# Score and exponential stages of the first attention block re-cut from head pairs to single heads, with their place in the stage timeline

A Trainium2 kernel in raw Bass, reviewed for correctness before it was run.

## The reference

~~~python
import numpy as np
import jax
import jax.numpy as jnp
def _softmax(x, axis=-1):
    return jax.nn.softmax(x, axis=axis)
def _gelu(x):
    return jax.nn.gelu(x, approximate=True)
def _silu(x):
    return jax.nn.silu(x)
def _sigmoid(x):
    return jax.nn.sigmoid(x)
def _layernorm(x, axis=-1, eps=1e-05):
    m = jnp.mean(x, axis=axis, keepdims=True)
    v = jnp.var(x, axis=axis, keepdims=True)
    return (x - m) / jnp.sqrt(v + eps)
def _scatter_add(tgt, idx, src, axis=0):
    return tgt.at[idx].add(src)
def _segment_sum(src, seg, n):
    return jax.ops.segment_sum(src, seg, n)
kernel_name = 'mk_conv_attn_hybrid_d2_conv_nchw128_r2_a4537f'
def setup_inputs(seed: int=0):
    np.random.seed(seed)
    _w = jnp.asarray
    def _rec_inputs():
        import jax
        import jax.numpy as jnp
        _gk = jax.random.key(seed)
        x = -0.0005207 + 1.001 * jax.random.normal(jax.random.fold_in(_gk, 1), (4, 64, 32, 32), jnp.float32)
        return x
    x = _rec_inputs()
    def _L0_conv_setup():
        import jax, jax.numpy as jnp
        import numpy as np
        B, C, H, W = (4, 64, 32, 32)
        HEADS = 4
        HD = C // HEADS
        HIDDEN = 2 * C
        EPS = 1e-05
        def layernorm(x, w, b):
            mu = jnp.mean(x, axis=-1, keepdims=True)
            var = jnp.mean(jnp.square(x - mu), axis=-1, keepdims=True)
            return (x - mu) * jax.lax.rsqrt(var + EPS) * w + b
        key = jax.random.key(seed)
        ks = jax.random.split(key, 8)
        s = 0.02
        return {'x': jax.random.normal(ks[0], (B, C, H, W), dtype=jnp.float32), 'ln1_w': jnp.ones((C,), jnp.float32), 'ln1_b': jnp.zeros((C,), jnp.float32), 'qkv_w': jax.random.normal(ks[1], (3 * C, C), jnp.float32) * s, 'proj_w': jax.random.normal(ks[2], (C, C), jnp.float32) * s, 'proj_b': jnp.zeros((C,), jnp.float32), 'ln2_w': jnp.ones((C,), jnp.float32), 'ln2_b': jnp.zeros((C,), jnp.float32), 'fc1_w': jax.random.normal(ks[3], (HIDDEN, C), jnp.float32) * s, 'fc1_b': jnp.zeros((HIDDEN,), jnp.float32), 'fc2_w': jax.random.normal(ks[4], (C, HIDDEN), jnp.float32) * s, 'fc2_b': jnp.zeros((C,), jnp.float32)}
    _L0_conv_all = _L0_conv_setup()
    _L0_conv_in = {k: v for k, v in _L0_conv_all.items() if k in ('ln1_w', 'ln1_b', 'qkv_w', 'proj_w', 'proj_b', 'ln2_w', 'ln2_b', 'fc1_w', 'fc1_b', 'fc2_w', 'fc2_b')}
    del _L0_conv_all
    def _L1_attn_setup():
        import jax, jax.numpy as jnp
        import numpy as np
        EMB, HEADS, K = (64, 8, 32)
        key = jax.random.key(seed)
        ks = jax.random.split(key, 6)
        b, t, e, h = (2, 1024, EMB, HEADS)
        s = 1.0 / np.sqrt(e).astype(np.float32)
        x = jax.random.normal(ks[0], (b, t, e), jnp.float32)
        Wq = jax.random.normal(ks[1], (e * h, e), jnp.float32) * s
        Wk = jax.random.normal(ks[2], (e * h, e), jnp.float32) * s
        Wv = jax.random.normal(ks[3], (e * h, e), jnp.float32) * s
        Wu = jax.random.normal(ks[4], (e, h * e), jnp.float32) * (1.0 / np.sqrt(h * e).astype(np.float32))
        bu = jnp.zeros((e,), jnp.float32)
        return {'x': x, 'Wq': Wq, 'Wk': Wk, 'Wv': Wv, 'Wu': Wu, 'bu': bu}
    _L1_attn_all = _L1_attn_setup()
    _L1_attn_in = {k: v for k, v in _L1_attn_all.items() if k in ('Wq', 'Wk', 'Wv', 'Wu', 'bu')}
    del _L1_attn_all
    def _L1_ffn_setup():
        import jax, jax.numpy as jnp
        import numpy as np
        BN_EPS = 1e-05
        key = jax.random.key(seed)
        k1, k2, k3 = jax.random.split(key, 3)
        B, T, I, H = (32, 1024, 64, 64)
        x = jax.random.normal(k1, (B, T, I), dtype=jnp.float32)
        W = jax.random.normal(k2, (H, I), dtype=jnp.float32) * (1.0 / np.sqrt(I))
        V = jnp.linalg.qr(jax.random.normal(k3, (H, H), dtype=jnp.float32))[0]
        gamma = jnp.ones((H,), dtype=jnp.float32)
        beta = jnp.zeros((H,), dtype=jnp.float32)
        return {'x': x, 'W': W, 'V': V, 'gamma': gamma, 'beta': beta}
    _L1_ffn_all = _L1_ffn_setup()
    _L1_ffn_in = {k: v for k, v in _L1_ffn_all.items() if k in ('W', 'V', 'gamma', 'beta')}
    del _L1_ffn_all
    return {'x': x, 'L0_conv_ln1_w': _L0_conv_in['ln1_w'], 'L0_conv_ln1_b': _L0_conv_in['ln1_b'], 'L0_conv_qkv_w': _L0_conv_in['qkv_w'], 'L0_conv_proj_w': _L0_conv_in['proj_w'], 'L0_conv_proj_b': _L0_conv_in['proj_b'], 'L0_conv_ln2_w': _L0_conv_in['ln2_w'], 'L0_conv_ln2_b': _L0_conv_in['ln2_b'], 'L0_conv_fc1_w': _L0_conv_in['fc1_w'], 'L0_conv_fc1_b': _L0_conv_in['fc1_b'], 'L0_conv_fc2_w': _L0_conv_in['fc2_w'], 'L0_conv_fc2_b': _L0_conv_in['fc2_b'], 'L1_attn_Wq': _L1_attn_in['Wq'], 'L1_attn_Wk': _L1_attn_in['Wk'], 'L1_attn_Wv': _L1_attn_in['Wv'], 'L1_attn_Wu': _L1_attn_in['Wu'], 'L1_attn_bu': _L1_attn_in['bu'], 'L1_ffn_W': _L1_ffn_in['W'], 'L1_ffn_V': _L1_ffn_in['V'], 'L1_ffn_gamma': _L1_ffn_in['gamma'], 'L1_ffn_beta': _L1_ffn_in['beta']}
def reference(x, L0_conv_ln1_w, L0_conv_ln1_b, L0_conv_qkv_w, L0_conv_proj_w, L0_conv_proj_b, L0_conv_ln2_w, L0_conv_ln2_b, L0_conv_fc1_w, L0_conv_fc1_b, L0_conv_fc2_w, L0_conv_fc2_b, L1_attn_Wq, L1_attn_Wk, L1_attn_Wv, L1_attn_Wu, L1_attn_bu, L1_ffn_W, L1_ffn_V, L1_ffn_gamma, L1_ffn_beta):
    import jax
    import jax.numpy as jnp
    def _L0_conv_ref(x, ln1_w, ln1_b, qkv_w, proj_w, proj_b, ln2_w, ln2_b, fc1_w, fc1_b, fc2_w, fc2_b):
        import jax, jax.numpy as jnp
        import numpy as np
        B, C, H, W = (4, 64, 32, 32)
        HEADS = 4
        HD = C // HEADS
        HIDDEN = 2 * C
        EPS = 1e-05
        def layernorm(x, w, b):
            mu = jnp.mean(x, axis=-1, keepdims=True)
            var = jnp.mean(jnp.square(x - mu), axis=-1, keepdims=True)
            return (x - mu) * jax.lax.rsqrt(var + EPS) * w + b
        b, c, h, w = x.shape
        n = h * w
        x_ln = layernorm(jnp.transpose(x, (0, 2, 3, 1)), ln1_w, ln1_b)
        qkv = jnp.einsum('bhwc,oc->bohw', x_ln, qkv_w)
        q, k, v = jnp.split(qkv, 3, axis=1)
        q = q.reshape(b, HEADS, HD, n)
        k = k.reshape(b, HEADS, HD, n)
        v = v.reshape(b, HEADS, HD, n)
        scale = 1.0 / jnp.sqrt(jnp.float32(HD))
        scores = jnp.einsum('bhdn,bhdm->bhnm', q, k) * scale
        attn = jax.nn.softmax(scores, axis=-1)
        out = jnp.einsum('bhnm,bhdm->bhdn', attn, v)
        out = out.reshape(b, c, h, w)
        out = jnp.einsum('bchw,oc->bohw', out, proj_w) + proj_b[None, :, None, None]
        x = x + out
        x_ln2 = layernorm(jnp.transpose(x, (0, 2, 3, 1)), ln2_w, ln2_b)
        x_flat = x_ln2.reshape(b, n, c)
        hdn = jax.nn.gelu(jnp.einsum('bnc,oc->bno', x_flat, fc1_w) + fc1_b, approximate=False)
        x_mlp = jnp.einsum('bno,co->bnc', hdn, fc2_w) + fc2_b
        x_mlp = jnp.transpose(x_mlp.reshape(b, h, w, c), (0, 3, 1, 2))
        return x + x_mlp
    def _L1_attn_ref(x, Wq, Wk, Wv, Wu, bu):
        import jax, jax.numpy as jnp
        import numpy as np
        EMB, HEADS, K = (64, 8, 32)
        b, t, e = x.shape
        h, k = (HEADS, K)
        tp = t + k - 1
        scale = e ** 0.25
        xp = jnp.pad(x, ((0, 0), (k - 1, 0), (0, 0)))
        q = (x @ Wq.T).reshape(b, t, h, e) / scale
        kk = (xp @ Wk.T).reshape(b, tp, h, e) / scale
        v = (xp @ Wv.T).reshape(b, tp, h, e)
        idx = jnp.arange(t)[:, None] + jnp.arange(k)[None, :]
        kw = kk[:, idx]
        vw = v[:, idx]
        dot = jnp.einsum('bthe,btkhe->bthk', q, kw)
        attn = jax.nn.softmax(dot, axis=-1)
        out = jnp.einsum('bthk,btkhe->bthe', attn, vw)
        out = out.reshape(b, t, h * e)
        return out @ Wu.T + bu
    def _L1_ffn_ref(x, W, V, gamma, beta):
        import jax, jax.numpy as jnp
        import numpy as np
        BN_EPS = 1e-05
        B, T, H = (x.shape[0], x.shape[1], W.shape[0])
        Wx = jnp.einsum('bti,hi->bth', x, W)
        flat = Wx.reshape(B * T, H)
        mean = jnp.mean(flat, axis=0)
        var = jnp.var(flat, axis=0)
        Wx = ((flat - mean) * jax.lax.rsqrt(var + BN_EPS) * gamma + beta).reshape(B, T, H)
        Vt = V.T
        def step(yt, wx_t):
            yt = jax.nn.sigmoid(wx_t + yt @ Vt)
            return (yt, yt)
        y0 = jnp.zeros((B, H), dtype=Wx.dtype)
        _, ys = jax.lax.scan(step, y0, jnp.swapaxes(Wx, 0, 1))
        return jnp.swapaxes(ys, 0, 1)
    def _gn(v, G=32, eps=1e-05):
        B_, C_, H_, W_ = v.shape
        g = v.reshape(B_, G, C_ // G, H_, W_)
        m = jnp.mean(g, axis=(2, 3, 4), keepdims=True)
        s = jnp.var(g, axis=(2, 3, 4), keepdims=True)
        return ((g - m) / jnp.sqrt(s + eps)).reshape(v.shape)
    def _ln_c(v, eps=1e-06):
        m = jnp.mean(v, axis=1, keepdims=True)
        s = jnp.var(v, axis=1, keepdims=True)
        return (v - m) / jnp.sqrt(s + eps)
    def _ln_t(v, eps=1e-05):
        m = jnp.mean(v, axis=-1, keepdims=True)
        s = jnp.var(v, axis=-1, keepdims=True)
        return (v - m) / jnp.sqrt(s + eps)
    def _to_tokens(v):
        B_, C_, H_, W_ = v.shape
        return v.reshape(B_, C_, H_ * W_).transpose(0, 2, 1)
    def _from_tokens(t, like):
        B_, C_, H_, W_ = like.shape
        return t.transpose(0, 2, 1).reshape(B_, C_, H_, W_)
    x = _L0_conv_ref(x, L0_conv_ln1_w, L0_conv_ln1_b, L0_conv_qkv_w, L0_conv_proj_w, L0_conv_proj_b, L0_conv_ln2_w, L0_conv_ln2_b, L0_conv_fc1_w, L0_conv_fc1_b, L0_conv_fc2_w, L0_conv_fc2_b)
    t = _to_tokens(x)
    t = t + _L1_attn_ref(_ln_t(t), L1_attn_Wq, L1_attn_Wk, L1_attn_Wv, L1_attn_Wu, L1_attn_bu)
    t = t + _L1_ffn_ref(_ln_t(t), L1_ffn_W, L1_ffn_V, L1_ffn_gamma, L1_ffn_beta)
    x = _from_tokens(t, x)
    return x
_drawn_inputs = setup_inputs
def setup_inputs(seed=0):
    import zlib
    import numpy as np
    out = dict(_drawn_inputs(seed))
    spreads = {'L0_conv_ln1_w': (1.0, 0.6),
     'L0_conv_ln1_b': (0.0, 0.8),
     'L0_conv_proj_b': (0.0, 0.1),
     'L0_conv_ln2_w': (1.0, 0.6),
     'L0_conv_ln2_b': (0.0, 2.0),
     'L0_conv_fc1_b': (0.0, 0.57),
     'L0_conv_fc2_b': (0.0, 0.1),
     'L1_attn_bu': (0.0, 0.1),
     'L1_ffn_gamma': (1.0, 0.6),
     'L1_ffn_beta': (0.0, 0.507)}
    factors = {'L0_conv_qkv_w': 8.0, 'L0_conv_proj_w': 8.0, 'L0_conv_fc1_w': 3.204}
    for name, (base, spread) in spreads.items():
        noise = np.random.default_rng([zlib.crc32(name.encode()), seed]).standard_normal(out[name].shape)
        drawn = base * np.exp(spread * noise) if base else spread * noise
        out[name] = jnp.asarray(drawn.astype(out[name].dtype))
    for name, factor in factors.items():
        out[name] = (out[name] * factor).astype(out[name].dtype)
    return out
~~~

## The kernel before

This version passed the check below.

Parts that the change does not touch are left out, as marked.

~~~python
from contextlib import ExitStack
import concourse.bass as bass
from concourse import mybir
F32 = mybir.dt.float32
BF16 = mybir.dt.bfloat16
I32 = mybir.dt.int32
ALU = mybir.AluOpType
ACT = mybir.ActivationFunctionType
AX_X = mybir.AxisListType.X
P = 128
B, C, N = 4, 64, 1024
HALF = N // 2
H0 = 4
HD = C // H0
HP = P // H0
KT = N // P
PARTS = 3
RUNS = (((0, 2), (1, 1), (2, 0)), ((0, 1), (1, 0)), ((0, 0),))
TERMS = sum(len(r) for r in RUNS)
KQ = TERMS * HD
QT = KT // 2
ROWS = H0 * QT
PIECES = ROWS * 2
UNITS = KT * 2
H1 = 8
W = 32
TQ = 4
TG = HALF // TQ
NG = P // (H1 * TQ)
GU = TG // NG
GK = W + TQ
BLOCKS = HALF // W
BK = 2 * W
BQ = H1 * W
PAD = W - 1
XW = HALF + W
STAGES = 8
TOKS = 4
BPS = BLOCKS // STAGES
UPS = GU // STAGES
GSEL = 2
UPG = GU // GSEL
L = 16
CH = HALF // L
COLS = B * CH
WARM = 12
ALL_PASSES = 2 * CH
START_TOL = 2.0 ** -18
GRAM_LIMIT = 4.0
VECTORS = ["ln1_w", "ln1_b", "proj_b", "ln2_w", "ln2_b", "fc1_b", "fc2_b", "attn_b", "gamma", "beta"]
FIRST = {"mean_c": P, "vectors": len(VECTORS), "wq": P, "wk": P, "wv": P}
REST = {"ident": P, "mean_all": P, "shift_half": P, "den_select": P, "window_mask": 2 * UPS * GK, "block_mask": BPS * BQ,
        "block_ones": P, "part_scale": 4, "wproj": C, "wfc1": 2 * P, "wfc2": C, "w_in": P, "v_rec": P}
EARLY = {"w1q": H1 * C, "w1k": H1 * C, "w1v": H1 * C, "w1u": H1 * C, "unit_select": UPG * P}
def layernorm_stages(b, which):
    return [(n, b, which) for n in ("ln_mean", "ln_square", "ln_var", "ln_scale")]
def project_stages(b):
    return [*layernorm_stages(b, 1), ("project", b), ("split", b)]
def max_stages(b, half, units):
    pieces = [("max_piece", b, half, i) for i in range(PIECES)]
    per = -(-PIECES // (units - 1))
    out = [pieces[i * per:(i + 1) * per] for i in range(units - 1)]
    return out + [[("max_neg", b, half), ("max_rows", b, half), ("max_parts", b, half)]]
def rest_stages(b):
    out = [("den", b), ("den_exp", b), ("o_norm", b), ("proj", b), *layernorm_stages(b, 2), ("fc1", b), ("fc2", b),
           *layernorm_stages(b, 3), ("keys", b)]
    out.append(("round", b))
    for h in range(H1):
        out.append(("queries", b, h))
        if h:
            out.append(("round_query", b, h - 1))
    out += [("tokens", b, 0), ("round_query", b, H1 - 1)] + [("tokens", b, r) for r in range(1, TOKS)]
    out += [("windows", b, r) for r in range(STAGES)]
    out += [("win_max", b), ("win_rows", b), ("win_parts", b), ("blk_scores", b, 0), ("blk_mask", b, 0)]
    for r in range(STAGES):
        if r + 1 < STAGES:
            out.append(("blk_scores", b, r + 1))
        out.append(("blk_den", b, r))
        if r + 1 < STAGES:
            out.append(("blk_mask", b, r + 1))
        out.append(("blk_out", b, r))
    out += [("unify", b, h) for h in range(0, H1, 2)]
    return out + [*layernorm_stages(b, 4), ("wx", b)]
def attend_stages(b):
    out = []
    for half in range(2):
        if half == 0:
            ahead = max_stages(b, 1, KT)
        else:
            ahead = max_stages(b + 1, 0, KT) if b + 1 < B else [[] for _ in range(KT)]
        for j in range(KT):
            u = half * KT + j
            pieces = ahead[j]
            k = len(pieces) // 2
            out += [("scores", b, u, 0), *pieces[:k], ("scores", b, u, 1), *pieces[k:]]
            if u:
                out.append(("values", b, u - 1))
    return out + [("values", b, UNITS - 1)]
ROOM = {"ln_mean": 3.0, "ln_square": 2.0, "ln_var": 3.0, "ln_scale": 2.0, "den": 3.0, "den_exp": 2.0, "o_norm": 3.0,
        "proj": 2.0, "fc1": 3.0, "fc2": 3.0, "keys": 3.0, "round": 0.0, "round_query": 0.0, "queries": 1.0, "tokens": 1.0, "windows": 1.0,
        "win_max": 4.0, "win_rows": 3.0, "win_parts": 3.0, "blk_scores": 1.0, "blk_mask": 0.5, "blk_den": 1.0, "blk_out": 0.5,
        "unify": 0.25, "wx": 1.0}
def order_of_stages():
    out = [*project_stages(0), ("products",), *(x for unit in max_stages(0, 0, 2) for x in unit)]
    for b in range(B):
        main = attend_stages(b)
        first = project_stages(b + 1) if b + 1 < B else []
        other = rest_stages(b - 1) if b else []
        start = 3 * len(first)
        room = [ROOM.get(name, 1.0) for name, *_ in other]
        done = 0
        for i, x in enumerate(main):
            out.append(x)
            if i % 3 == 2 and i < start:
                out.append(first[i // 3])
            share = sum(room) * max(0, i + 1 - start) / (len(main) - start)
            while done < len(other) and sum(room[:done + 1]) <= share + 1e-6:
                out.append(other[done])
                done += 1
        out += other[done:]
    return out + rest_stages(B - 1)
def build(nc, a, out):
    with ExitStack() as ctx:
        def sb(name, shape, dt=F32):
            return ctx.enter_context(nc.sbuf_tensor(name, shape, dt))
        def sem(name):
            return ctx.enter_context(nc.semaphore(name))
        pack = {n: sb("s_" + n, [P, sum(cols.values())]) for n, cols in (("first", FIRST), ("rest", REST))}
        zs = sb("zs", [P, GU * 2 * GK + TG * H1 * TQ // 2])
        pack["early"] = zs[:, 0:sum(EARLY.values())]
        t = {}
        for which, cols in (("first", FIRST), ("rest", REST), ("early", EARLY)):
            at = 0
            for n, width in cols.items():
                t[n] = pack[which][:, at:at + width]
                at += width
        v = {n: t["vectors"][:, i:i + 1] for i, n in enumerate(VECTORS)}
        for n in ("w1q", "w1k", "w1v", "w1u"):
            t[n] = t[n].rearrange("p (h m) -> p h m", h=H1)
        t["wfc1"] = t["wfc1"].rearrange("p (a m) -> p a m", a=2)
        t["unit_select"] = t["unit_select"][0:PARTS * 2 * UPG, :].rearrange("p (u m) -> p u m", u=UPG)
        eps = sb("eps", [P, 1])
        unit_sel = sb("unit_sel", [PARTS * 2 * UPG, UPG, P], BF16)
        abd = sb("abd", [P, H1, P])
        gbd = sb("gbd", [P, H1, P])
        X = sb("X", [P, B, HALF])
        ln_d = sb("ln_d", [P, HALF])
        ln_q = sb("ln_q", [P, HALF])
        ln_l = sb("ln_l", [P, HALF])
        ln_r = sb("ln_r", [P, HALF])
        x_ln = sb("x_ln", [P, HALF])
        qk_part = sb("qk_part", [P, 2, PARTS, HALF], BF16)
        qk_rows = qk_part[:, :, :, :].rearrange("p q r n -> p (q r) n")
        hi_rows = qk_rows[:, 0:2 * PARTS:2 * PARTS - 1, :]
        mid_rows = qk_rows[:, 1:2 * PARTS - 1:2 * PARTS - 3, :]
        qk_rest = sb("qk_rest", [P, 2, HALF])
        QX = [sb(f"QX{i}", [KQ + PARTS, 2, H0, HALF], BF16) for i in range(2)]
        KX = [sb(f"KX{i}", [KQ + PARTS, 2, H0, HALF], BF16) for i in range(2)]
        VT = [sb(f"VT{i}", [P, KT, H0, HP]) for i in range(2)]
        part_max = sb("part_max", [P, ROWS, 2])
# ... lines 161 to 165 left out
        rlog = sb("rlog", [P, 2, HALF])
        probs = sb("probs", [P, 2, H0, HALF])
        o_sb = sb("o_sb", [P, 2, HALF])
        rden = sb("rden", [P, 2, HALF])
# ... lines 170 to 185 left out
        m1_mid = sb("m1_mid", [PARTS * 2 * UPG, GSEL, P], BF16)
        m1_part = sb("m1_part", [PARTS * 2 * UPG, GSEL, P], BF16)
        p1 = sb("p1", [P, 2, BPS * BQ])
        x3 = sb("x3", [P, B, HALF])
        wx = sb("wx", [P, L, B, CH])
        ys = probs[:, 0, :, :].rearrange("p a n -> p (a n)").rearrange("p (s b c) -> p s b c", s=L, b=B)
        y0 = sb("y0", [P, B, CH])
        y0n = sb("y0n", [P, B, CH])
        ydiff = sb("ydiff", [P, B, CH])
        stat = sb("stat", [P, 16])
        bn_parts = sb("bn_parts", [P, B, 6])
        flag = sb("flag", [1, 2], I32)
        res = probs[:, 1, :, :]
        S = ctx.enter_context(nc.psum_tensor("S", [P, 2, 512], F32))
        O = ctx.enter_context(nc.psum_tensor("O", [P, 512], F32))
        R = ctx.enter_context(nc.psum_tensor("R", [P, 3, 512], F32))
        M = ctx.enter_context(nc.psum_tensor("M", [P, 2, 512], F32))
        scratch = nc.dram_tensor("qk_scratch", [B, 2, 2, PARTS, HD, H0, HALF], BF16, kind="Internal").ap()
        names = """x0_in first_in x_in rest_in early_in fills pool_fills ones_rows unit_sel_done abd_mm gbd_mm abd_done
            ln_mean ln_ctr ln_sq ln_var ln_log ln_rstd ln_norm ln_out
            qk_mm v_mm qk_hi qk_rst qk_mid qk_lo qk_dram qk_in v_copied
            max_mm max_red negmax negmax_t mx_h mx_r mx_m mx_done shift_in
            st_mm exp_done pv_mm o_copied den_mm den_log rden_done den_prod rden_new o_normed proj_mm x1_done
            fc1_mm gelu_done fc2_mm x2_done
            shift_mm xbd_a xbd_pad xbd_cast z_mm z_copied z_cast tok_mm tok_copied
            sw_mm sw_masked sw_max m1_rep m1_t m1_h m1_r m1_m m1_done
            s1_mm p1_exp p1_masked den1_mm den1_log rden1_done den1_prod rden1_new pv1_mm y1_done fin_mm x3_done
            wx_mm wx_copied bn_part bn_own bn_mm bn_mean bn_shift bn_sq bn_var bn_log bn_rstd bn_a bn_b bn_done
            gram_mm gram_sum gram_share ydiff_m pre_mm y_done ends_mm y0_moved y0_done ydiff_a ydiff_b
            dmax_t flag_a flag_b xpre_mm xy_done xends_mm xy0_done res_done out_done""".split()
        g = {n: sem(n) for n in names}
        def half_rows(h):
            return slice(h * C, (h + 1) * C)
        timeline = order_of_stages()
        lns = [a for name, *a in timeline if name == "ln_mean"]
        affine = [a for a in lns if a[1] in (1, 2)]
        def ln_no(b, which):
            return lns.index([b, which])
        def ln_in(b, which):
            return {1: X[:, b, :], 2: x1[:, :], 3: x2[:, :], 4: x3[:, b, :]}[which]
        def ln_banks(which):
            return (1, 2) if which == 4 else (0, 1)
        def run(stages):
            for name, *args in timeline:
                if name in stages:
                    stages[name](*args)
        block = ctx.enter_context(nc.Block())
        @block.sync
        def _(sp):
            def load_x(b0, b1, signal):
                for half in range(2):
                    sp.dma_start(X[half_rows(half), b0:b1, :],
                                 a["x"][b0:b1, :, half * HALF:(half + 1) * HALF].rearrange("b c n -> c b n")).then_inc(g[signal], 16)
            load_x(0, 1, "x0_in")
            sp.dma_start(pack["first"][:], a["first"]).then_inc(g["first_in"], 16)
            sp.dma_start(pack["early"], a["early"]).then_inc(g["early_in"], 16)
            sp.dma_start(pack["rest"][:], a["rest"]).then_inc(g["rest_in"], 16)
            load_x(1, B, "x_in")
            def relayout(b):
                sp.wait_ge(g["qk_lo"], b + 1)
                for half in range(2):
                    sp.dma_start(scratch[b, half].rearrange("q r d h n -> (d h) (q r) n"),
                                 qk_rows[half_rows(half), :, :]).then_inc(g["qk_dram"], 16)
                sp.wait_ge(g["qk_dram"], 32 * (b + 1))
                if b >= 2:
                    sp.wait_ge(g["st_mm"], 2 * UNITS * (b - 1))
                row = 0
                for run_ in RUNS:
                    rows = len(run_) * HD
                    for q, dst in enumerate((QX[b % 2], KX[b % 2])):
                        p0 = run_[0][0] if q == 0 else PARTS - 1 - run_[0][1]
                        sp.dma_start(dst[row:row + rows, :, :, :].rearrange("p a h n -> p a (h n)"),
                                     scratch[b, :, q, p0:p0 + len(run_)].rearrange("a r d h n -> (r d) a (h n)")
                                     ).then_inc(g["qk_in"], 16)
                    row += rows
            def shift_rows(b, half):
                sp.wait_ge(g["mx_done"], 2 * b + half + 1)
                for p in range(PARTS):
                    sp.dma_start(QX[b % 2][KQ + p:KQ + p + 1, half, :, :].rearrange("o h (t n) -> o (h t) n", n=P),
                                 mx_part[p * ROWS:(p + 1) * ROWS, :]).then_inc(g["shift_in"], 16)
            run({"split": relayout, "max_parts": shift_rows})
            sp.wait_ge(g["res_done"], 1)
            for half in range(2):
                sp.dma_start(out[:, :, half * HALF:(half + 1) * HALF].rearrange("b c n -> c b n"),
                             res[half_rows(half), :, :]).then_inc(g["out_done"], 16)
            sp.wait_ge(g["out_done"], 32)
        @block.gpsimd
        def _(pool):
            nc.gpsimd.memset(eps[:], 1e-5).then_inc(g["pool_fills"], 1)
            for i in range(2):
                nc.gpsimd.memset(VT[i][:], 0.0).then_inc(g["pool_fills"], 1)
            pool.wait_ge(g["pool_fills"], 3)
            for i in range(2):
                nc.gpsimd.memset(VT[i][:, :, :, HD:HD + 1], 1.0).then_inc(g["pool_fills"], 1)
            nc.gpsimd.memset(xbd[:], 0.0)
            nc.gpsimd.memset(y0[:], 0.0).then_inc(g["pool_fills"], 1)
            for i in range(2):
                pool.wait_ge(g["pool_fills"], 6 + i)
                nc.gpsimd.memset(KX[i][KQ:KQ + PARTS, :, :, :], 1.0).then_inc(g["pool_fills"], 1)
        @block.tensor
        def _(pe):
            mm = nc.tensor.matmul
            def ln_mean(b, which):
                if which == 1 and b >= 3:
                    pe.wait_ge(g["wx_copied"], b - 2)
                elif which == 1 and b:
                    pe.wait_ge(g["qk_rst"], b)
                    pe.wait_ge(g["x_in"], 32)
                elif which == 2:
                    pe.wait_ge(g["x1_done"], b + 1)
                elif which == 3:
                    pe.wait_ge(g["x2_done"], b + 1)
                elif which == 4:
                    pe.wait_ge(g["x3_done"], b + 1)
                mm(R[:, ln_banks(which)[0], :], t["mean_c"], ln_in(b, which), start=True, stop=True).then_inc(g["ln_mean"], 1)
            def ln_var(b, which):
                pe.wait_ge(g["ln_sq"], ln_no(b, which) + 1)
                mm(R[:, ln_banks(which)[1], :], t["mean_c"], ln_q[:], start=True, stop=True).then_inc(g["ln_var"], 1)
            def project(b):
                pe.wait_ge(g["ln_out"], affine.index([b, 1]) + 1)
                mm(R[:, 0, :], t["wq"], x_ln[:], start=True, stop=True)
                mm(R[:, 1, :], t["wk"], x_ln[:], start=True, stop=True).then_inc(g["qk_mm"], 1)
                if b == 1:
                    pe.wait_ge(g["v_copied"], 1)
                for j in range(QT):
                    last = mm(R[:, 2, j * P:(j + 1) * P], x_ln[:, j * P:(j + 1) * P], t["wv"], start=True, stop=True)
                last.then_inc(g["v_mm"], 1)
            def max_piece(b, half, i):
                h, rest = divmod(i, QT * 2)
                nt, kh = divmod(rest, 2)
                hn = 2 * b + half
                n = hn * PIECES + i
                if i == 0:
                    pe.wait_ge(g["qk_in"], 16 * 2 * len(RUNS) * (b + 1))
                    if hn:
                        pe.wait_ge(g["mx_r"], hn)
                if n >= 2:
                    pe.wait_ge(g["max_red"], n - 1)
                mm(M[:, n % 2, :], QX[b % 2][0:KQ, half, h, nt * P:(nt + 1) * P], KX[b % 2][0:KQ, kh, h, :],
                   start=True, stop=True).then_inc(g["max_mm"], 1)
            def max_rows(b, half):
                pe.wait_ge(g["negmax"], 2 * b + half + 1)
                mm(M[0:PARTS * ROWS, 0, 0:P], neg_max[:], t["ident"], start=True, stop=True).then_inc(g["negmax_t"], 1)
            def scores(b, u, pair):
                half, j = divmod(u, KT)
                n = (b * UNITS + u) * 2 + pair
                if j == 0 and pair == 0:
                    pe.wait_ge(g["shift_in"], 16 * PARTS * (2 * b + half + 1))
                if n:
                    pe.wait_ge(g["exp_done"], n)
                for k in range(2):
                    h = pair * 2 + k
                    last = mm(S[:, k, :], KX[b % 2][:, j // QT, h, j % QT * P:(j % QT + 1) * P], QX[b % 2][:, half, h, :],
                              start=True, stop=True)
                last.then_inc(g["st_mm"], 1)
            def values(b, u):
                half, j = divmod(u, KT)
                n = b * UNITS + u
                if u == 0:
                    pe.wait_ge(g["v_copied"], b + 1)
                if j == 0 and n:
                    pe.wait_ge(g["o_copied"], 2 * b + half)
                pe.wait_ge(g["exp_done"], 2 * (n + 1))
                for h in range(H0):
                    last = mm(O[h * HP:(h + 1) * HP, :], VT[b % 2][:, j, h, :], probs[:, u % 2, h, :],
                              start=(j == 0), stop=(j == KT - 1))
                last.then_inc(g["pv_mm"], 1)
            def den(b):
                pe.wait_ge(g["o_copied"], 2 * (b + 1))
                if b + 2 < B:
                    pe.wait_ge(g["qk_rst"], b + 3)
                elif b:
                    pe.wait_ge(g["wx_copied"], b)
                for half in range(2):
                    last = mm(R[:, half, :], t["den_select"], o_sb[:, half, :], start=True, stop=True)
                last.then_inc(g["den_mm"], 1)
            def proj(b):
                pe.wait_ge(g["o_normed"], b + 1)
                if b + 2 < B:
                    pe.wait_ge(g["v_copied"], b + 3)
                for half in range(2):
                    last = mm(R[half_rows(half), 2, :], t["wproj"], o_norm[:, half, :], start=True, stop=True)
                last.then_inc(g["proj_mm"], 1)
            def fc1(b):
                pe.wait_ge(g["ln_out"], affine.index([b, 2]) + 1)
                for half in range(2):
                    last = mm(R[:, half, :], t["wfc1"][:, half, :], x_ln[:], start=True, stop=True)
                last.then_inc(g["fc1_mm"], 1)
            def fc2(b):
                pe.wait_ge(g["gelu_done"], b + 1)
                for half in range(2):
                    last = mm(R[half_rows(half), 2, :], t["wfc2"], hid[:, half, :], start=True, stop=True)
                last.then_inc(g["fc2_mm"], 1)
            def keys(b):
                pe.wait_ge(g["ln_norm"], ln_no(b, 3) + 1)
                mm(R[:, 2, 0:PAD], t["shift_half"], xh[:, HALF - PAD:HALF], start=True, stop=True).then_inc(g["shift_mm"], 1)
            def queries(b, h):
                if h == 2:
                    pe.wait_ge(g["xbd_pad"], b + 1)
                elif h >= 3:
                    pe.wait_ge(g["z_copied"], b * H1 + h - 2)
                mm(R[:, h % 3, :], abd[:, h, :], xh[:], start=True, stop=True).then_inc(g["z_mm"], 1)
            def tokens(b, r):
                pe.wait_ge(g["z_copied"], b * H1 + min(H1, 6 + r))
                if r == 0:
                    pe.wait_ge(g["xbd_a"], b + 1)
                elif r == 3:
                    pe.wait_ge(g["tok_copied"], b * TOKS + 1)
                for k in range(BLOCKS // TOKS):
                    i = r * (BLOCKS // TOKS) + k
                    last = nc.tensor.transpose(R[:, (2 + r) % 3, k * P:(k + 1) * P],
                                               xbd[:, i * W:i * W + BK, :].rearrange("p k a -> p (k a)"), t["ident"])
                last.then_inc(g["tok_mm"], 1)
            def windows(b, r):
                if r == 0:
                    pe.wait_ge(g["unit_sel_done"], 1)
                    pe.wait_ge(g["xbd_cast"], b + 1)
                    pe.wait_ge(g["z_cast"], H1 * (b + 1))
                if r < 3:
                    pe.wait_ge(g["tok_copied"], b * TOKS + 2 + r)
                else:
                    pe.wait_ge(g["sw_masked"], b * STAGES + r - 2)
                for k in range(UPS):
                    for gi in range(NG):
                        tg = (r * UPS + k) * NG + gi
                        last = mm(R[gi * 32:(gi + 1) * 32, r % 3, k * 2 * GK:(k + 1) * 2 * GK], z16[:, tg, :, :],
                                  xbd16[:, :, tg * TQ:tg * TQ + GK], start=True, stop=True)
                last.then_inc(g["sw_mm"], 1)
# ... lines 414 to 472 left out
            run({"products": products, "ln_mean": ln_mean, "ln_var": ln_var, "project": project, "max_piece": max_piece, "max_rows": max_rows,
                 "scores": scores, "values": values, "den": den, "proj": proj, "fc1": fc1, "fc2": fc2, "keys": keys,
                 "queries": queries, "tokens": tokens, "windows": windows, "win_rows": win_rows, "blk_scores": blk_scores,
                 "blk_den": blk_den, "unify": unify, "wx": wx_})
            pe.wait_ge(g["wx_copied"], B)
            pe.wait_ge(g["bn_own"], 1)
            mm(R[:, 0, 0:2], t["mean_all"], stat[:, 0:2], start=True, stop=True).then_inc(g["bn_mm"], 1)
            pe.wait_ge(g["bn_done"], 1)
            def rnn_step(step, prev, wait_prev, signal):
                bank = M[:, step % 2, 0:COLS]
                mm(bank, t["ident"], wx[:, step].rearrange("p b c -> p (b c)"), start=True, stop=False)
                wait_prev()
                mm(bank, t["v_rec"], prev.rearrange("p b c -> p (b c)"), start=False, stop=True).then_inc(signal, 1)
            mm(R[:, 2, 0:P], t["v_rec"], t["v_rec"], start=True, stop=True).then_inc(g["gram_mm"], 1)
            for ps, first in enumerate((L - WARM, 0)):
                for step in range(first, L):
                    n = ps * WARM + step - first
                    def wait_prev(step=step, n=n, first=first, ps=ps):
                        if step > first:
                            pe.wait_ge(g["y_done"], n)
                        elif ps:
                            pe.wait_ge(g["y0_done"], 1)
                    if n >= 2:
                        pe.wait_ge(g["y_done"], n - 1)
                    rnn_step(step, ys[:, step - 1] if step > first else y0[:], wait_prev, g["pre_mm"])
                pe.wait_ge(g["y_done"], n + 1)
                mm(R[:, 0, 0:B], t["shift_half"], ys[:, L - 1, :, CH - 1], start=True, stop=True).then_inc(g["ends_mm"], 1)
            pe.wait_ge(g["ydiff_b"], 1)
            mm(R[0:1, 1, 0:P], stat[:, 12:13], t["ident"], start=True, stop=True).then_inc(g["dmax_t"], 1)
            pe.wait_ge(g["flag_b"], 1)
            moved = pe.value_load(flag[0:1, 0:1])
            with pe.If(moved):
                with pe.Fori(0, ALL_PASSES) as i:
                    for step in range(L):
                        if step >= 2:
                            pe.wait_ge(g["xy_done"], i * L + step - 1)
                        def wait_prev(step=step):
                            if step:
                                pe.wait_ge(g["xy_done"], i * L + step)
                        rnn_step(step, ys[:, step - 1] if step else y0[:], wait_prev, g["xpre_mm"])
                    pe.wait_ge(g["xy_done"], i * L + L)
                    mm(R[:, 0, 0:B], t["shift_half"], ys[:, L - 1, :, CH - 1], start=True, stop=True).then_inc(g["xends_mm"], 1)
                    pe.wait_ge(g["xy0_done"], i + 1)
        @block.scalar
        def _(act):
            A = nc.scalar.activation
            def ln_square(b, which):
                act.wait_ge(g["ln_ctr"], ln_no(b, which) + 1)
                A(ln_q[:], ln_d[:], ACT.Square).then_inc(g["ln_sq"], 1)
            def ln_var(b, which):
                i = ln_no(b, which)
                act.wait_ge(g["ln_var"], i + 1)
                A(ln_l[:], R[:, ln_banks(which)[1], :], ACT.Ln, bias=eps[:, 0:1]).then_inc(g["ln_log"], 1)
                act.wait_ge(g["ln_log"], i + 1)
                A(ln_r[:], ln_l[:], ACT.Exp, scale=-0.5).then_inc(g["ln_rstd"], 1)
            def project(b):
                act.wait_ge(g["qk_mm"], b + 1)
                if b:
                    act.wait_ge(g["qk_dram"], 32 * b)
                A(hi_rows, R[:, 0:2, :], ACT.Copy).then_inc(g["qk_hi"], 1)
                act.wait_ge(g["v_mm"], b + 1)
                if b >= 2:
                    act.wait_ge(g["pv_mm"], UNITS * (b - 1))
                for half in range(2):
                    last = A(VT[b % 2][:, half * QT:(half + 1) * QT, :, 0:HD],
                             R[:, 2, :].rearrange("p (j a h d) -> p a j h d", j=QT, a=2, h=H0)[:, half], ACT.Copy)
                last.then_inc(g["v_copied"], 1)
            def scores(b, u, pair):
                n = b * UNITS + u
                if n >= 2 and pair == 0:
                    act.wait_ge(g["pv_mm"], n - 1)
                act.wait_ge(g["st_mm"], 2 * n + pair + 1)
                A(probs[:, u % 2, 2 * pair:2 * pair + 2, :], S[:, :, :], ACT.Exp, scale=HD ** -0.5).then_inc(g["exp_done"], 1)
            def den(b):
                act.wait_ge(g["den_mm"], b + 1)
                A(rlog[:], R[:, 0:2, :], ACT.Ln).then_inc(g["den_log"], 1)
            def den_exp(b):
                act.wait_ge(g["den_log"], b + 1)
                A(rden[:], rlog[:], ACT.Exp, scale=-1.0).then_inc(g["rden_done"], 1)
            def fc1(b):
                act.wait_ge(g["fc1_mm"], b + 1)
                A(hid[:, :, :], R[:, 0:2, :], ACT.Gelu, bias=v["fc1_b"]).then_inc(g["gelu_done"], 1)
                nc.scalar.preload_act_table_set("natural_log_exp_and_others")
            def queries(b, h):
                act.wait_ge(g["z_mm"], b * H1 + h + 1)
                A(z[:, :, h, :], R[:, h % 3, :].rearrange("p (t q) -> p t q", q=TQ), ACT.Copy).then_inc(g["z_copied"], 1)
            def blk_scores(b, r):
                n = b * STAGES + r
                act.wait_ge(g["s1_mm"], n + 1)
                if n >= 2:
                    act.wait_ge(g["pv1_mm"], n - 1)
                A(p1[:, r % 2, :], R[:, 0, :], ACT.Exp).then_inc(g["p1_exp"], 1)
            def blk_den(b, r):
                n = b * STAGES + r
                act.wait_ge(g["den1_mm"], n + 1)
                if n >= 2:
                    act.wait_ge(g["y1_done"], n - 1)
                A(rlog[:, r % 2, :], R[:, 1, :], ACT.Ln).then_inc(g["den1_log"], 1)
                act.wait_ge(g["den1_log"], n + 1)
                A(rden[:, r % 2, :], rlog[:, r % 2, :], ACT.Exp, scale=-1.0).then_inc(g["rden1_done"], 1)
            def wx_(b):
                act.wait_ge(g["wx_mm"], b + 1)
                A(wx[:, :, b, :], R[:, 0, :].rearrange("p (c s) -> p s c", s=L), ACT.Copy).then_inc(g["wx_copied"], 1)
            def products():
                act.wait_ge(g["abd_mm"], 1)
                act.wait_ge(g["fills"], 2)
                for half in range(2):
                    A(abd[half_rows(half), :, half_rows(half)],
                      S[half_rows(half), :, :].rearrange("p k (h m) -> p (k h) m", h=4)[:, :, half_rows(half)],
                      ACT.Copy, scale=0.125).then_inc(g["abd_done"], 1)
                act.wait_ge(g["gbd_mm"], 1)
                for half in range(2):
                    A(gbd[half_rows(half), :, half_rows(half)],
                      M[half_rows(half), :, :].rearrange("p k (h m) -> p (k h) m", h=4)[:, :, half_rows(half)],
                      ACT.Copy).then_inc(g["abd_done"], 1)
            act.wait_ge(g["pool_fills"], 5)
            nc.scalar.preload_act_table_set("natural_log_exp_and_others")
            run({"products": products, "ln_square": ln_square, "ln_var": ln_var, "project": project, "scores": scores, "den": den,
                 "den_exp": den_exp, "fc1": fc1, "queries": queries, "blk_scores": blk_scores, "blk_den": blk_den, "wx": wx_})
            act.wait_ge(g["bn_var"], 1)
            A(stat[:, 7:8], stat[:, 6:7], ACT.Ln, bias=eps[:, 0:1]).then_inc(g["bn_log"], 1)
            act.wait_ge(g["bn_log"], 1)
            A(stat[:, 8:9], stat[:, 7:8], ACT.Exp, scale=-0.5).then_inc(g["bn_rstd"], 1)
            nc.scalar.preload_act_table(ACT.Sigmoid)
            for n, step in enumerate([*range(L - WARM, L), *range(L)]):
                act.wait_ge(g["pre_mm"], n + 1)
                A(ys[:, step].rearrange("p b c -> p (b c)"), M[:, step % 2, 0:COLS], ACT.Sigmoid).then_inc(g["y_done"], 1)
            act.wait_ge(g["flag_b"], 1)
            moved = act.value_load(flag[0:1, 0:1])
            with act.If(moved):
                with act.Fori(0, ALL_PASSES) as i:
                    for step in range(L):
                        act.wait_ge(g["xpre_mm"], i * L + step + 1)
                        A(ys[:, step].rearrange("p b c -> p (b c)"), M[:, step % 2, 0:COLS], ACT.Sigmoid).then_inc(g["xy_done"], 1)
        @block.vector
        def _(dve):
            TT, TS, STT = nc.vector.tensor_tensor, nc.vector.tensor_scalar, nc.vector.scalar_tensor_tensor
            def products():
# ... lines 611 to 613 left out
            def ln_mean(b, which):
                if which == 1 and b == 1:
                    dve.wait_ge(g["x_in"], 32)
                dve.wait_ge(g["ln_mean"], ln_no(b, which) + 1)
# ... lines 618 to 661 left out
            def values(b, u):
                half, j = divmod(u, KT)
                if j < KT - 1:
                    return
                dve.wait_ge(g["pv_mm"], b * UNITS + u + 1)
                if b:
                    dve.wait_ge(g["o_normed"], b)
# ... lines 669 to 694 left out
            def round_query(b, h):
                dve.wait_ge(g["z_copied"], b * H1 + h + 1)
                if b and h == 0:
                    dve.wait_ge(g["fin_mm"], b)
                nc.vector.tensor_copy(z16[:, :, h, :], z[:, :, h, :]).then_inc(g["z_cast"], 1)
# ... lines 700 to 807 left out
def kernel(**inputs):
# ... lines 809 to 824 left out
    arr["shift_half"] = (pp[:, None] + C == pp[None]).astype(f)
    arr["den_select"] = (pp[:, None] == pp[None] // HP * HP + HD).astype(f)
    q, k = (pp % (H1 * TQ)) % TQ, np.arange(GK)
    ok = (k[None] >= q[:, None]) & (k[None] - q[:, None] < W)
    arr["window_mask"] = np.tile(np.where(ok, 0.0, -1e30).astype(f), (1, 2 * UPS))
# ... lines 830 to 832 left out
    arr["block_mask"] = np.tile(np.where(ok, 1e30, 0.0).astype(f), (1, BPS))
# ... lines 834 to 840 left out
    wqkv = g["L0_conv_qkv_w"]
    turned = [wqkv[i * C:(i + 1) * C].reshape(H0, HD, C).transpose(1, 0, 2).reshape(C, C) for i in range(2)]
    arr["wq"], arr["wk"], arr["wv"] = both(turned[0].T), both(turned[1].T), both(wqkv[2 * C:].T)
    wp = np.zeros((P, C), f)
    for h in range(H0):
        wp[h * HP:h * HP + HD] = g["L0_conv_proj_w"].T[h * HD:(h + 1) * HD]
    arr["wproj"] = wp
    w1 = np.zeros((P, 2, P), f)
# ... lines 849 to 871 left out
    for n in arrays:
        aps[n] = nc.dram_tensor(n, arrays[n].shape, mybir.dt.from_np(arrays[n].dtype), kind="ExternalInput").ap()
    out = nc.dram_tensor("result", (B, C, N), F32, kind="ExternalOutput").ap()
# ... lines 875 to 878 left out
~~~

## The change

The score matmuls and their exponentials used to work on two heads at a time: both banks of `S` were filled, then one activation drained both, so TensorE and ScalarE took turns. The new version handles one head per stage and alternates the two banks of `S`, so TensorE can fill one bank while ScalarE exponentiates the other. The counts on `st_mm` and `exp_done` move from two to four per unit. The row-max pieces of the next half are spread between the four score stages of each unit.

~~~diff
--- before.py
+++ after.py
@@ -90,10 +90,10 @@
             ahead = max_stages(b + 1, 0, KT) if b + 1 < B else [[] for _ in range(KT)]
         for j in range(KT):
             u = half * KT + j
             pieces = ahead[j]
-            k = len(pieces) // 2
-            out += [("scores", b, u, 0), *pieces[:k], ("scores", b, u, 1), *pieces[k:]]
+            for h in range(H0):
+                out += [("scores", b, u, h), *pieces[h::H0]]
             if u:
                 out.append(("values", b, u - 1))
     return out + [("values", b, UNITS - 1)]
 ROOM = {"ln_mean": 3.0, "ln_square": 2.0, "ln_var": 3.0, "ln_scale": 2.0, "den": 3.0, "den_exp": 2.0, "o_norm": 3.0,
@@ -247,9 +247,9 @@
                     sp.dma_start(scratch[b, half].rearrange("q r d h n -> (d h) (q r) n"),
                                  qk_rows[half_rows(half), :, :]).then_inc(g["qk_dram"], 16)
                 sp.wait_ge(g["qk_dram"], 32 * (b + 1))
                 if b >= 2:
-                    sp.wait_ge(g["st_mm"], 2 * UNITS * (b - 1))
+                    sp.wait_ge(g["st_mm"], H0 * UNITS * (b - 1))
                 row = 0
                 for run_ in RUNS:
                     rows = len(run_) * HD
                     for q, dst in enumerate((QX[b % 2], KX[b % 2])):
@@ -325,28 +325,25 @@
                    start=True, stop=True).then_inc(g["max_mm"], 1)
             def max_rows(b, half):
                 pe.wait_ge(g["negmax"], 2 * b + half + 1)
                 mm(M[0:PARTS * ROWS, 0, 0:P], neg_max[:], t["ident"], start=True, stop=True).then_inc(g["negmax_t"], 1)
-            def scores(b, u, pair):
+            def scores(b, u, h):
                 half, j = divmod(u, KT)
-                n = (b * UNITS + u) * 2 + pair
-                if j == 0 and pair == 0:
+                n = (b * UNITS + u) * H0 + h
+                if j == 0 and h == 0:
                     pe.wait_ge(g["shift_in"], 16 * PARTS * (2 * b + half + 1))
-                if n:
-                    pe.wait_ge(g["exp_done"], n)
-                for k in range(2):
-                    h = pair * 2 + k
-                    last = mm(S[:, k, :], KX[b % 2][:, j // QT, h, j % QT * P:(j % QT + 1) * P], QX[b % 2][:, half, h, :],
-                              start=True, stop=True)
-                last.then_inc(g["st_mm"], 1)
+                if n >= 2:
+                    pe.wait_ge(g["exp_done"], n - 1)
+                mm(S[:, n % 2, :], KX[b % 2][:, j // QT, h, j % QT * P:(j % QT + 1) * P], QX[b % 2][:, half, h, :],
+                   start=True, stop=True).then_inc(g["st_mm"], 1)
             def values(b, u):
                 half, j = divmod(u, KT)
                 n = b * UNITS + u
                 if u == 0:
                     pe.wait_ge(g["v_copied"], b + 1)
                 if j == 0 and n:
                     pe.wait_ge(g["o_copied"], 2 * b + half)
-                pe.wait_ge(g["exp_done"], 2 * (n + 1))
+                pe.wait_ge(g["exp_done"], H0 * (n + 1))
                 for h in range(H0):
                     last = mm(O[h * HP:(h + 1) * HP, :], VT[b % 2][:, j, h, :], probs[:, u % 2, h, :],
                               start=(j == 0), stop=(j == KT - 1))
                 last.then_inc(g["pv_mm"], 1)
@@ -536,14 +533,14 @@
                 for half in range(2):
                     last = A(VT[b % 2][:, half * QT:(half + 1) * QT, :, 0:HD],
                              R[:, 2, :].rearrange("p (j a h d) -> p a j h d", j=QT, a=2, h=H0)[:, half], ACT.Copy)
                 last.then_inc(g["v_copied"], 1)
-            def scores(b, u, pair):
+            def scores(b, u, h):
                 n = b * UNITS + u
-                if n >= 2 and pair == 0:
+                if n >= 2 and h == 0:
                     act.wait_ge(g["pv_mm"], n - 1)
-                act.wait_ge(g["st_mm"], 2 * n + pair + 1)
-                A(probs[:, u % 2, 2 * pair:2 * pair + 2, :], S[:, :, :], ACT.Exp, scale=HD ** -0.5).then_inc(g["exp_done"], 1)
+                act.wait_ge(g["st_mm"], H0 * n + h + 1)
+                A(probs[:, u % 2, h, :], S[:, (H0 * n + h) % 2, :], ACT.Exp, scale=HD ** -0.5).then_inc(g["exp_done"], 1)
             def den(b):
                 act.wait_ge(g["den_mm"], b + 1)
                 A(rlog[:], R[:, 0:2, :], ACT.Ln).then_inc(g["den_log"], 1)
             def den_exp(b):
~~~

## The check

The check is the build for the chip, then a run in the instruction-level simulator with its race detector on. The run must end, and the outputs must be finite and agree with the reference within bounds. The ways it can end:

A. it passes
B. a data race: two accesses to the same memory (SBUF, PSUM or DRAM) that nothing orders, a PSUM bank conflict among them
C. a semaphore race: a wait that different increments can meet, or an increment or clear that is not ordered with a wait and can change what the wait sees
D. deadlock or hang: instructions wait on each other for ever, whether the build finds the cycle, the simulator stops, or the run times out
E. NaN or inf turns up in an output or on the way
F. wrong values: finite, but they differ from the reference by more than the check allows
G. a read of memory that was never written or still holds another tile's data, or an access out of bounds
H. the build refuses the kernel: no space, an operand or instruction that the hardware rules do not allow, or a check of the builder such as low-precision accumulation
I. the chip stops the program with an error

## The review, before the run

**PSUM `S`.** Only `scores` touches `S` in the attention loop; PE writes bank `n % 2` and ACT reads bank `(H0 * n + h) % 2`.
- PE's `n` is `(b * UNITS + u) * H0 + h`, so both sides name the same bank.
- Reuse is guarded by `pe.wait_ge(g["exp_done"], n - 1)`. That means exponentials 0 to n-2 are finished, and n-2 is the last reader of that bank.
- ACT waits for `H0 * n + h + 1` matmuls, which includes its own.
- PE and ACT now overlap only on different banks. The Trainium skill's PSUM page says such access runs clean.
- Scores 0 and 1 have no `exp_done` wait. The old first pair wrote both banks under the same `shift_in` wait, so nothing was lost there.

**`probs`.** ACT waits for `pv_mm` of unit n-2 at head 0, and the other three heads follow in ACT order. `values` waits for `H0 * (n + 1)` exponentials, which covers all four heads of its unit. Both are safe.

**`QX`/`KX` reuse.** `relayout` waits for `H0 * UNITS * (b - 1)`. There are 64 `st_mm` increments per batch, so b = 2 waits for 64 and b = 3 for 128. This is right.

**Scores against values.** On PE, `values(b, u-1)` still follows all scores of unit u, and `values(b, u-2)` precedes them. The exponential at head 0 of unit u can therefore always get its `pv_mm`. There is no cycle here.

**Shapes.** Each matmul is 128 by 512 into one bank. The activation reads `[P, 512]` and writes `[P, 512]`. The arithmetic is unchanged.

**Timeline order of the max pieces.** This place deserves the least trust. The old code cut `pieces` into two contiguous runs, `pieces[:k]` and `pieces[k:]`, which kept the order. The new code emits `pieces[h::H0]` after head h, a stride of four, and that keeps the order only for lists of at most four entries.
- `KT` = 8 and `QT` = 4, so `ROWS` = 16 and `PIECES` = 32.
- `max_stages(b, half, KT)` has `per = -(-32 // 7)` = 5. The lists hold 5, 5, 5, 5, 5, 5 and 2 pieces, then the three closing stages.
- For a list of five, `pieces[0::4]` is pieces 0 and 4. The emitted order is 0, 4, 1, 2, 3.
- The list of two and the closing list (`max_neg`, `max_rows`, `max_parts`) keep their order.

PE's `max_piece` counts by piece index, not by position: `n = hn * PIECES + i` and `pe.wait_ge(g["max_red"], n - 1)`.

The first unit of batch 0 takes `max_stages(0, 1, KT)`, with hn = 1. The earlier half, emitted in order by `max_stages(0, 0, 2)`, leaves 32 reductions. PE's program now runs as follows:
- `scores(0,0,0)` issues.
- Piece 0 has n = 32 and waits for 31. It issues.
- Piece 4 has n = 36 and waits for `max_red` >= 35.

Only 33 max matmuls have been issued by then, so at most 33 reductions can ever finish. Pieces 1, 2 and 3 stand behind piece 4 in PE's own in-order program. The missing increments can never come.

The DVE side of `max_piece` is not shown. One increment per reduction is nonetheless forced: with more, the old `n - 1` wait would not have protected the bank; with fewer, the old version would have stalled.

ACT then stops at `scores(0,0,1)`, waiting for `st_mm` >= 2. SP stops on `mx_done` for half 1. DVE follows the same timeline and has no further max matmul to consume. Nothing else can raise `max_red`.

**Could something else fail first?** The stages before `scores(0,0,0)` come from untouched lists in the same order, so no new access pair appears before the stall. No operand is illegal and no memory is newly unwritten. If the wait were somehow satisfied, pieces 0 and 4 would share bank 0 of `M` back to back, but execution does not get that far.

Chances: A 2%, B 2%, C 1%, D 93%, E 0.3%, F 1%, G 0.3%, H 0.3%, I 0.1%.

Forecast: D

## The result

The version deadlocked.

~~~text
DeadlockException: Deadlock detected!
simulate(): machine quiescent with 17 timeline(s) still parked — deadlock:
  core 0 I-273: parked on DeviceAcquire { device: Engine { engine: PE, component: WAIT_STAGE }, role: OTHER, parts: DeviceParts { mask: 65535, mode: 0 } }
  core 0 I-273: parked on SemWait { wait: SyncWait { sync_type: semaphore, id: 130, ant_name: Some("max_red"), wait_mode: sem_ge_imm, wait_value: Some(35), wait_reg: None }, receive_overhead_ns: 29 }
  core 0 I-275: parked on DeviceAcquire { device: Engine { engine: PE, component: WAIT_STAGE }, role: OTHER, parts: DeviceParts { mask: 65535, mode: 0 } }
  core 0 I-3165: parked on SemWait { wait: SyncWait { sync_type: semaphore, id: 138, ant_name: Some("st_mm"), wait_mode: sem_ge_imm, wait_value: Some(2), wait_reg: None }, receive_overhead_ns: 8 }
  core 0 I-3167: parked on DeviceAcquire { device: Engine { engine: Activation, component: WAIT_STAGE }, role: OTHER, parts: DeviceParts { mask: 65535, mode: 0 } }
  core 0 I-3169: parked on DeviceAcquire { device: Engine { engine: Activation, component: WAIT_STAGE }, role: OTHER, parts: DeviceParts { mask: 65535, mode: 0 } }
  core 0 I-3171: parked on DeviceAcquire { device: Engine { engine: Activation, component: WAIT_STAGE }, role: OTHER, parts: DeviceParts { mask: 65535, mode: 0 } }
  core 0 I-3173: parked on DeviceAcquire { device: Engine { engine: Activation, component: WAIT_STAGE }, role: OTHER, parts: DeviceParts { mask: 65535, mode: 0 } }
  core 0 I-3175: parked on DeviceAcquire { device: Engine { engine: Activation, component: WAIT_STAGE }, role: OTHER, parts: DeviceParts { mask: 65535, mode: 0 } }
  core 0 I-3177: parked on DeviceAcquire { device: Engine { engine: Activation, component: WAIT_STAGE }, role: OTHER, parts: DeviceParts { mask: 65535, mode: 0 } }
  core 0 I-3179: parked on DeviceAcquire { device: Engine { engine: Activation, component: WAIT_STAGE }, role: OTHER, parts: DeviceParts { mask: 65535, mode: 0 } }
  core 0 I-3181: parked on DeviceAcquire { device: Engine { engine: Activation, component: WAIT_STAGE }, role: OTHER, parts: DeviceParts { mask: 65535, mode: 0 } }
  core 0 I-4439: parked on SemWait { wait: SyncWait { sync_type: semaphore, id: 129, ant_name: Some("max_mm"), wait_mode: sem_ge_imm, wait_value: Some(37), wait_reg: None }, receive_overhead_ns: 7 }
  core 0 I-4441: parked on DeviceAcquire { device: Engine { engine: DVE, component: WAIT_STAGE }, role: OTHER, parts: DeviceParts { mask: 65535, mode: 0 } }
[cut]
~~~

## The repair

A later version passed the same check. Against the failing version:

~~~diff
--- before.py
+++ after.py
@@ -86,19 +86,19 @@
     for half in range(2):
         if half == 0:
             ahead = max_stages(b, 1, KT)
         else:
             ahead = max_stages(b + 1, 0, KT) if b + 1 < B else [[] for _ in range(KT)]
         for j in range(KT):
             u = half * KT + j
             pieces = ahead[j]
             for h in range(H0):
-                out += [("scores", b, u, h), *pieces[h::H0]]
+                out += [("scores", b, u, h), *pieces[len(pieces) * h // H0:len(pieces) * (h + 1) // H0]]
             if u:
                 out.append(("values", b, u - 1))
     return out + [("values", b, UNITS - 1)]
 ROOM = {"ln_mean": 3.0, "ln_square": 2.0, "ln_var": 3.0, "ln_scale": 2.0, "den": 3.0, "den_exp": 2.0, "o_norm": 3.0,
         "proj": 2.0, "fc1": 3.0, "fc2": 3.0, "keys": 3.0, "round": 0.0, "round_query": 0.0, "queries": 1.0, "tokens": 1.0, "windows": 1.0,
         "win_max": 4.0, "win_rows": 3.0, "win_parts": 3.0, "blk_scores": 1.0, "blk_mask": 0.5, "blk_den": 1.0, "blk_out": 0.5,
         "unify": 0.25, "wx": 1.0}
 def order_of_stages():
     out = [*project_stages(0), ("products",), *(x for unit in max_stages(0, 0, 2) for x in unit)]
~~~

## Why

The fault is the line `out += [("scores", b, u, h), *pieces[h::H0]]`. PE, DVE, ACT and SP walk the same timeline, so this line sets the order in which PE issues the max matmuls and the order in which DVE reduces them. With `H0` = 4, a stride of four keeps the order only for lists of at most four entries.

`max_stages(b, half, KT)` cuts `PIECES` = 32 into lists of `per = -(-PIECES // (units - 1))` = 5. For such a list, `pieces[0::4]` is pieces 0 and 4, so the emitted order is 0, 4, 1, 2, 3.

`max_piece` uses the piece index as a count of work already done. It sets `n = hn * PIECES + i` and waits with `pe.wait_ge(g["max_red"], n - 1)`. That holds only while pieces are issued in index order.

The first list of five is used in unit 0 of batch 0, for half 1, where `hn` = 1. The preceding half comes from `max_stages(0, 0, 2)`, in order, and leaves 32 matmuls and 32 reductions.

PE's order from there is `scores(0,0,0)`, piece 0, piece 4, `ln_mean(1,1)`, `scores(0,0,1)`, piece 1, and so on.
- Piece 0 has n = 32 and waits for `max_red` >= 31. It passes, and becomes max matmul number 33.
- Piece 4 has n = 36 and waits for `max_red` >= 35. Only 33 max matmuls have been issued, so at most 33 reductions can have finished. This is the `max_red` wait with `wait_value: Some(35)`.

DVE meets the pieces in the same order. Its `max_piece` is among the lines left out, but its parked wait is `max_mm` at 37. That is 36 + 1, the same index used as a count.

So DVE stands at piece 4 waiting for 37 matmuls out of 33. PE stands at piece 4 waiting for 35 reductions. Pieces 1, 2 and 3, and every later piece, lie behind both waits in program order, so the missing increments cannot come.

ACT has passed `scores(0,0,0)` and waits for `st_mm` >= 2 in `scores(0,0,1)`. That matmul stands behind piece 4 in PE's program. ACT is a bystander.

The repair replaces the stride with `pieces[len(pieces) * h // H0:len(pieces) * (h + 1) // H0]`. A list of five becomes 0:1, 1:2, 2:3 and 3:5. The list of two and the three closing stages also stay in order. Joined end to end, the four slices give the original list for any length, so index and count agree again on PE and on DVE.

This cures the cause. No wait is weakened, and the pieces are still spread over the four heads.

The repair changes only that line. The per-head matmuls, the alternating banks of `S`, the `H0` factors on `st_mm` and `exp_done`, and the `relayout` wait all remain in the version that passed. They have nothing to do with the deadlock.

The tool text is cut and prints no semaphore values. That `max_red` stood at exactly 33 is therefore counted from the code, not read. The later lists of five carry the same misorder, but no run reached them.

## On a chip

The kernel would hang on a chip as well, because the waits ask for increments that stand behind them in PE's and DVE's own programs. This rests on the code and on the Trainium skill's TensorE page ("TensorE: Matmul & The Clock Gate"), which says matmuls stay in program order and only weight loads are pulled ahead; its page "Debugging Trainium Hangs" lists unsatisfiable semaphore waits as a cause of hangs. No chip run is shown.

## The review in hindsight

The review was right. The deciding step was to write out one list: "For a list of five, `pieces[0::4]` is pieces 0 and 4." It then set that order against a wait computed from the piece index and reached `max_red` >= 35 and `st_mm` >= 2, both of which the tool prints.

One side remark is wrong: "SP stops on `mx_done` for half 1." In the timeline `("split", 1)` is inserted after main stage 17, inside unit 1, while `("max_parts", 0, 1)` comes only in unit 7. After `shift_rows(0, 0)`, SP therefore reaches `relayout(1)` first and stops on `sp.wait_ge(g["qk_lo"], b + 1)`. The cut tool text does not show SP, and the verdict does not depend on it.

The remark that DVE "has no further max matmul to consume" holds but is incomplete. DVE is itself parked, on `max_mm` at 37, and is the other half of the mutual wait.

## What to carry to other kernels

When a change reorders or redistributes stages, find every wait whose threshold is computed from a stage's index, since it assumes that stages are issued in index order. Write out the emitted order for the real list lengths: a strided slice `x[h::k]` with k of at least 2, concatenated over h, permutes any list longer than k, while contiguous slices keep it. Where two in-order engines walk the same reordered list and count each other's work, one item moved forward can stop both.
